# A change to a kernel

A Trainium2 kernel in Tile for eight cores. Each change is traced through the code before it is run; then its result is given, and at the end why.

## The inputs

From the reference program:

~~~python
kernel_name = 'mk_vit_tower_d1_tok_img512_r4_0a3ec5'
~~~

The reference program's inputs, by name, type and shape, before any split over the cores:

~~~text
x: bfloat16 [64, 3, 224, 224]
L0_tok_w: bfloat16 [128, 768]
L0_tok_b: bfloat16 [128]
L0_attn_Wq: bfloat16 [512, 128]
L0_attn_Wkv: bfloat16 [1024, 128]
L0_attn_Wo: bfloat16 [128, 512]
L0_ffn_router_w: bfloat16 [11, 128]
L0_ffn_W1: bfloat16 [6, 128, 341]
L0_ffn_b1: bfloat16 [6, 341]
L0_ffn_W2: bfloat16 [6, 341, 128]
L0_ffn_b2: bfloat16 [6, 128]
~~~

## The kernel

This version passes the check below.

~~~python
from contextlib import ExitStack
import concourse.bass as bass
import concourse.tile as tile
from concourse import mybir
from concourse.replica_groups import PhysicalAddress, get_dma_mask_from_physical, logical_to_physical_core_id
BF = mybir.dt.bfloat16
F32 = mybir.dt.float32
I32 = mybir.dt.int32
ET = mybir.EngineType
U32 = mybir.dt.uint32
AF = mybir.ActivationFunctionType
OP = mybir.AluOpType
AX = mybir.AxisListType
PARTS = [(6,), (5, 1), (4, 2), (4, 1, 1), (3, 3), (3, 2, 1), (3, 1, 1, 1), (2, 2, 2),
         (2, 2, 1, 1), (2, 1, 1, 1, 1), (1, 1, 1, 1, 1, 1)]
GROUP = [list(range(8))]
def input_shard_spec():
    return {"x": (None, None, "core_a", "core_b")}
def kernel(tc, ins, outs):
    nc = tc.nc
    ins = {k: v[:] for k, v in ins.items()}
    x = ins["x"]
    out = outs[0][:]
    es = ExitStack()
    def bc(ap, dim, n):
        shp = list(ap.shape)
        shp[dim] = n
        return ap.broadcast_to(shp)
    def after(inst, gate):
        tc.add_manual_dep(inst.ins, gate.ins.name,
                          mybir.DependencyInfo(mybir.DependencyClass.NoSync, mybir.DependencyReason.DATA),
                          reason="one table load")
    with es:
        con = es.enter_context(tc.sbuf_pool(name="con", bufs=1))
        wk = es.enter_context(tc.sbuf_pool(name="wk", bufs=2))
        big = es.enter_context(tc.psum_pool(name="big", bufs=3))
        sm = es.enter_context(tc.psum_pool(name="sm", bufs=2))
        pid = nc.sync.partition_id()
        hb = pid % 2
        xs = con.tile([128, 2, 64, 112], BF, name="xs")
        nc.scalar.preload_act_table_set("natural_log_exp_and_others")
        wt = con.tile([128, 1024], BF, name="wt")
        nc.scalar.dma_start(out=wt[:, 0:768], in_=ins["L0_tok_w"])
        def load(c, hf, s, r, w0, w1, d0):
            p0 = hf * 64 + c * 16
            nc.sync.dma_start(out=xs[p0:p0 + 16, s, :, d0:d0 + w1 - w0],
                              in_=x[:, c, bass.ds(hb * 64 + r * 16, 16), w0:w1].rearrange("b h w -> h b w"))
        for c in range(3):
            load(c, 0, 0, 0, 0, 64, 0)
            load(c, 0, 1, 1, 0, 64, 0)
        bt = con.tile([128, 128], BF, name="bt")
        nc.scalar.dma_start(out=bt[:], in_=bc(ins["L0_tok_b"].unsqueeze(0), 0, 128))
        wq = con.tile([128, 4, 128], BF, name="wq")
        nc.sync.dma_start(out=wq[:], in_=ins["L0_attn_Wq"].rearrange("(p c) d -> p c d", c=4))
        wkv = con.tile([128, 8, 128], BF, name="wkv")
        nc.sync.dma_start(out=wkv[:], in_=ins["L0_attn_Wkv"].rearrange("(p c) d -> p c d", c=8))
        wo = con.tile([128, 512], BF, name="wo")
        nc.sync.dma_start(out=wo[:], in_=ins["L0_attn_Wo"])
        for c in range(3):
            p0 = 64 + c * 16
            load(c, 1, 0, 2, 0, 64, 0)
            nc.sync.dma_start(out=xs[p0:p0 + 16, 1, :, 0:16],
                              in_=x[:, c, 48:64, 48:64].rearrange("b h w -> h b w"))
            nc.sync.dma_start(out=xs[p0:p0 + 16, 1, :, 16:64],
                              in_=x[:, c, 48:64, bass.ds(hb * 64, 48)].rearrange("b h w -> h b w"))
        for c in range(3):
            load(c, 0, 0, 0, 64, 112, 64)
            load(c, 0, 1, 1, 64, 112, 64)
            load(c, 1, 0, 2, 64, 96, 64)
            load(c, 1, 1, 2, 96, 112, 64)
        rw = con.tile([16, 128], BF, name="rw")
        nc.sync.dma_start(out=rw[0:11], in_=ins["L0_ffn_router_w"])
        w1s, w2s, b1s = [], [], []
        SLOT = {0: [(0, 0)], 1: [(0, 1)], 2: [(0, 2), (1, 3)], 3: [(1, 4)], 4: [(1, 5)],
                5: [(1, 6), (2, 7)], 6: [(2, 8)], 7: [(2, 9)]}
        for g in range(2):
            b1r = con.tile([8, 128], BF, name=f"b1r_{g}")
            fb = ins["L0_ffn_b1"][3 * g:3 * g + 3].rearrange("e f -> (e f)")
            nc.vector.memset(b1r[:], 0.0)
            nc.sync.dma_start(out=b1r[0:7], in_=fb[0:896].rearrange("(t p) -> t p", p=128))
            nc.sync.dma_start(out=b1r[7:8, 0:127], in_=fb[896:1023].unsqueeze(0))
            b1s.append(b1r)
        b2b = con.tile([128, 6, 128], BF, name="b2b")
        for g in range(2):
            w1 = con.tile([128, 1024], BF, name=f"w1_{g}")
            nc.vector.memset(w1[:, 1023:1024], 0.0)
            nc.sync.dma_start(out=w1[:, 0:1023].rearrange("p (e f) -> p e f", e=3),
                              in_=ins["L0_ffn_W1"][3 * g:3 * g + 3].rearrange("e d f -> d e f"))
            w2 = con.tile([128, 10, 128], BF, name=f"w2_{g}")
            nc.vector.memset(w2[:, 2:4], 0.0)
            nc.vector.memset(w2[:, 6:8], 0.0)
            nc.vector.memset(w2[:, 9], 0.0)
            f2 = ins["L0_ffn_W2"][3 * g:3 * g + 3].rearrange("e f d -> (e f) d")
            nc.sync.dma_start(out=w2[:, 0:2], in_=f2[0:256].rearrange("(t p) d -> p t d", p=128))
            nc.sync.dma_start(out=w2[0:85, 2], in_=f2[256:341])
            nc.sync.dma_start(out=w2[85:128, 3], in_=f2[341:384])
            nc.sync.dma_start(out=w2[:, 4:6], in_=f2[384:640].rearrange("(t p) d -> p t d", p=128))
            nc.sync.dma_start(out=w2[0:42, 6], in_=f2[640:682])
            nc.sync.dma_start(out=w2[42:128, 7], in_=f2[682:768])
            nc.sync.dma_start(out=w2[:, 8], in_=f2[768:896])
            nc.sync.dma_start(out=w2[0:127, 9], in_=f2[896:1023])
            if g == 0:
                nc.sync.dma_start(out=b2b[:], in_=bc(ins["L0_ffn_b2"].unsqueeze(0), 0, 128))
            w1s.append(w1)
            w2s.append(w2)
        ident = con.tile([128, 128], BF, name="ident")
        nc.gpsimd.memset(ident[:], 0.0)
        nc.gpsimd.affine_select(out=ident[:], in_=ident[:], pattern=[[-1, 128]], compare_op=OP.not_equal,
                                fill=1.0, base=0, channel_multiplier=1)
        nc.vector.memset(wt[:, 768:1024], 0.0)
        mask = con.tile([128, 2, 64], BF, name="mask")
        nc.gpsimd.memset(mask[:], 0.0)
        for tr in range(2):
            sg = 1 if tr else -1
            for X in range(2):
                v = mask[X * 64:X * 64 + 64, tr]
                nc.gpsimd.affine_select(out=v, in_=v, pattern=[[sg, 64]], compare_op=OP.is_ge,
                                        fill=-8.0e6, base=0, channel_multiplier=-sg)
        sel = con.tile([128, 8, 64], BF, name="sel")
        for X in range(2):
            nc.vector.tensor_copy(
                out=sel[X * 64:X * 64 + 64],
                in_=bc(ident[X * 64:X * 64 + 64, X * 64:X * 64 + 8].unsqueeze(2), 2, 64))
        pw = con.tile([128, 11, 6], F32, name="pw")
        nc.vector.memset(pw[:], 0.0)
        for i, p in enumerate(PARTS):
            j = 0
            while j < len(p):
                k = j
                while k < len(p) and p[k] == p[j]:
                    k += 1
                nc.vector.memset(pw[:, i, j:k], p[j] / 6.0)
                j = k
        iota = con.tile([128, 11], F32, name="iota")
        nc.gpsimd.iota(iota[:], pattern=[[1, 11]], base=0, channel_multiplier=0,
                       allow_small_or_imprecise_dtypes=True)
        onesb = con.tile([128, 1], BF, name="onesb")
        nc.vector.memset(onesb[:], 1.0)
        one0 = con.tile([128, 128], BF, name="one0")
        nc.vector.memset(one0[:], 0.0)
        nc.vector.memset(one0[0:1], 1.0)
        epsb = con.tile([128, 1], F32, name="epsb")
        nc.vector.memset(epsb[:], 1e-5)
        mpads = []
        for i in range(2):
            mp = con.tile([128, 128], BF, name=f"mpad{i}")
            nc.vector.memset(mp[:], 0.0)
            mpads.append(mp)
        h2 = con.tile([128, 16, 128], F32, name="h2")
        y2T = con.tile([128, 2048], BF, name="y2T")
        nc.gpsimd.memset(h2[:, 13:16], 0.0)
        nc.gpsimd.memset(h2[64:128, 12], 0.0)
        nc.gpsimd.memset(y2T[:, 1600:2048], 0.0)
        vs = con.tile([128, 13, 8, 65], BF, name="vs")
        nc.vector.memset(vs[:, :, :, 64:65], 1.0)
        wtT = con.tile([128, 16, 128], BF, name="wtT")
        pt = big.tile([128, 2048], BF, name="pt", tag="big")
        for pwi in range(16):
            ap = wt[:].rearrange("p (c h w) -> p (c h) w", c=4, h=16)[:, :, pwi]
            for hf in range(2):
                nc.tensor.transpose(pt[hf * 64:hf * 64 + 64, pwi * 128:(pwi + 1) * 128], ap, ident[:])
        warm = big.tile([128, 1024], F32, name="warm", tag="big")
        for i in range(8):
            nc.tensor.matmul(warm[:, (i % 2) * 512:(i % 2) * 512 + 512], lhsT=ident[:], rhs=wt[:, 0:512],
                             start=True, stop=True)
        wtTf = wtT[:].rearrange("p a b -> p (a b)")
        nc.vector.tensor_copy(out=wtTf[:, 0:1024], in_=pt[:, 0:1024])
        nc.scalar.copy(out=wtTf[:, 1024:2048], in_=pt[:, 1024:2048])
        qkvT = con.tile([128, 12, 128], BF, name="qkvT")
        woT = con.tile([128, 4, 128], BF, name="woT")
        rwT = con.tile([128, 2, 16], BF, name="rwT")
        b1T = con.tile([128, 2, 8], F32, name="b1T")
        def prep_qkv():
            pt2 = big.tile([128, 2048], BF, name="pt2", tag="big")
            for c in range(12):
                nc.tensor.transpose(pt2[:, c * 128:(c + 1) * 128], wq[:, c] if c < 4 else wkv[:, c - 4], ident[:])
            q2 = qkvT[:].rearrange("p a b -> p (a b)")
            src_q = pt2[:, 0:512].rearrange("d (c p) -> d c p", c=4)
            src_kv = pt2[:, 512:1536].rearrange("d (c p) -> d c p", c=8)
            nc.vector.tensor_copy(out=q2[:, 0:512].rearrange("d (p c) -> d c p", c=4), in_=src_q)
            nc.scalar.copy(out=q2[:, 512:1024].rearrange("d (p c) -> d c p", c=8), in_=src_kv[:, :, 0:64])
            nc.vector.tensor_copy(out=q2[:, 1024:1536].rearrange("d (p c) -> d c p", c=8), in_=src_kv[:, :, 64:128])
        def prep_wo():
            pt3 = sm.tile([128, 1024], BF, name="pt3", tag="sm")
            for c in range(4):
                nc.tensor.transpose(pt3[:, c * 128:(c + 1) * 128], wo[:, c * 128:(c + 1) * 128], ident[:])
            nc.vector.tensor_copy(out=woT[:].rearrange("p a b -> p (a b)"), in_=pt3[:, 0:512])
        def prep_small():
            pt4 = sm.tile([128, 1024], BF, name="pt4", tag="sm")
            nc.tensor.transpose(pt4[:, 0:11], rw[0:11, :], ident[0:11, 0:11])
            for g in range(2):
                nc.tensor.transpose(pt4[:, 16 + 8 * g:24 + 8 * g], b1s[g][:], ident[0:8, 0:8])
            nc.vector.tensor_copy(out=rwT[:, 0, 0:11], in_=pt4[:, 0:11])
            nc.vector.tensor_scalar(out=rwT[:, 1, 0:11], in0=pt4[:, 0:11], scalar1=0.5, scalar2=None, op0=OP.mult)
            nc.vector.tensor_copy(out=b1T[:].rearrange("p a b -> p (a b)"), in_=pt4[:, 16:32])
        hs = con.tile([128, 13, 128], F32, name="hs")
        yT = con.tile([128, 1664], BF, name="yT")
        qT = con.tile([128, 4, 1600], BF, name="qT")
        kT = con.tile([128, 4, 1600], BF, name="kT")
        chunks = [(0, 4), (4, 8), (8, 12), (12, 13)]
        ach = [(2 * g, min(2 * g + 2, 13)) for g in range(7)]
        def npart(pos):
            return 64 if pos == 12 else 128
        gates = []
        def ln_a(src, p0, p1, nm, dve=False, pool=False):
            n = p1 - p0
            P = npart(p0)
            st = wk.tile([128, 4, 6], F32, name="st" + nm)
            mv = wk.tile([128, 4, 2], F32, name="mv" + nm)
            for i in range(n):
                nc.vector.bn_stats(out=st[0:P, i], in_=src[0:P, p0 + i])
                nc.vector.bn_aggr(out=mv[0:P, i], in_=st[0:P, i])
            rs = wk.tile([128, 4], F32, name="rs" + nm)
            if dve:
                v = wk.tile([128, 4], F32, name="lnv")
                vh = wk.tile([128, 4], F32, name="lnvh")
                t = wk.tile([128, 4], F32, name="lnt")
                it = wk.tile([128, 4], I32, name="lni")
                y0 = wk.tile([128, 4], I32, name="lny")
                nc.vector.tensor_scalar(out=v[0:P, 0:n], in0=mv[0:P, 0:n, 1], scalar1=1e-5, scalar2=None, op0=OP.add)
                nc.vector.tensor_scalar(out=it[0:P, 0:n], in0=v[0:P, 0:n].bitcast(I32), scalar1=1, scalar2=None,
                                        op0=OP.logical_shift_right)
                nc.vector.tensor_scalar(out=vh[0:P, 0:n], in0=v[0:P, 0:n], scalar1=-0.5, scalar2=None, op0=OP.mult)
                nc.vector.tensor_scalar(out=y0[0:P, 0:n], in0=it[0:P, 0:n], scalar1=-1.0, scalar2=float(0x5f3759df),
                                        op0=OP.mult, op1=OP.add)
                y = y0[0:P, 0:n].bitcast(F32)
                for _ in range(2):
                    nc.vector.tensor_tensor(out=t[0:P, 0:n], in0=vh[0:P, 0:n], in1=y, op=OP.mult)
                    nc.vector.tensor_tensor(out=t[0:P, 0:n], in0=t[0:P, 0:n], in1=y, op=OP.mult)
                    nc.vector.scalar_tensor_tensor(out=rs[0:P, 0:n], in0=t[0:P, 0:n], scalar=1.5, in1=y,
                                                   op0=OP.add, op1=OP.mult)
                    y = rs[0:P, 0:n]
            else:
              nc.scalar.activation(rs[0:P, 0:n], mv[0:P, 0:n, 1], AF.Ln, bias=epsb[0:P])
              gates.append(nc.scalar.activation(rs[0:P, 0:n], rs[0:P, 0:n], AF.Exp, scale=-0.5))
            nb = wk.tile([128, 4], F32, name="nb" + nm)
            nc.vector.scalar_tensor_tensor(out=nb[0:P, 0:n], in0=mv[0:P, 0:n, 0], scalar=-1.0, in1=rs[0:P, 0:n],
                                           op0=OP.mult, op1=OP.mult)
            ybs = []
            for i in range(n):
                yb = wk.tile([128, 128], BF, name="yb" + nm, bufs=8)
                ybs.append(yb)
                if i % 2 == 0 or dve:
                    (nc.gpsimd if pool else nc.vector).tensor_scalar(out=yb[0:P], in0=src[0:P, p0 + i], scalar1=mv[0:P, i, 0:1],
                                            scalar2=rs[0:P, i:i + 1], op0=OP.subtract, op1=OP.mult)
                else:
                    nc.scalar.activation(yb[0:P], src[0:P, p0 + i], AF.Identity, scale=rs[0:P, i:i + 1],
                                         bias=nb[0:P, i:i + 1])
            return ybs
        def ln_b(ybs, dstT, p0, p1, dve=False):
            n = p1 - p0
            P = npart(p0)
            ps = sm.tile([128, 512], BF, name="lnps", tag="sm")
            for i in range(n):
                nc.tensor.transpose(ps[:, i * 128:i * 128 + P], ybs[i][0:P], ident[0:P, 0:P])
            w = n * 128 if P == 128 else 64
            (nc.vector.tensor_copy if dve else nc.scalar.copy)(out=dstT[:, p0 * 128:p0 * 128 + w], in_=ps[:, 0:w])
        def tok_lhs(pos, pwi):
            hf = HF[pos]
            xv = xs[hf * 64:hf * 64 + 48]
            if pos == 12:
                return xv[:, 0, :, 80 + pwi]
            col = (0, 1, 2, 3, 0, 1, 2, 3, 4, 5, 6, 4)[pos]
            return xv.rearrange("p s b w -> p (s b) w")[:, :, col * 16 + pwi]
        HF = (0, 0, 0, 0, 1, 1, 1, 1, 0, 0, 0, 1, 1)
        def estep(*poss):
            AB = big.tile([128, 2, 512], F32, name="emb", tag="big")
            for pwi in range(16):
                for pos in poss:
                    hf = HF[pos]
                    nc.tensor.matmul(AB[0:npart(pos), hf, 0:128], lhsT=tok_lhs(pos, pwi),
                                     rhs=wtT[hf * 64:hf * 64 + 48, pwi], start=(pwi == 0), stop=(pwi == 15))
            for pos in poss:
                P = npart(pos)
                nc.vector.tensor_tensor(out=hs[0:P, pos], in0=AB[0:P, HF[pos], 0:128], in1=bt[0:P], op=OP.add)
        def qk_mm(ci, split=False):
            p0, p1 = ach[ci]
            c0 = p0 * 128
            w = 64 if p0 == 12 else 256
            for dst, b0 in ((qT, 0), (kT, 4)):
                ps = big.tile([128, 4, 256], F32, name="qkps", tag="big")
                for j in range(4):
                    nc.tensor.matmul(ps[:, j, 0:w], lhsT=qkvT[:, b0 + j], rhs=yT[:, c0:c0 + w], start=True, stop=True)
                if split:
                    nc.scalar.copy(out=dst[:, 0:2, c0:c0 + w], in_=ps[:, 0:2, 0:w])
                    nc.vector.tensor_copy(out=dst[:, 2:4, c0:c0 + w], in_=ps[:, 2:4, 0:w])
                else:
                    nc.scalar.copy(out=dst[:, :, c0:c0 + w], in_=ps[:, :, 0:w])
        def v_mm(ci):
            p0, p1 = ach[ci]
            for pos in range(p0, p1):
                P = npart(pos)
                ps = sm.tile([128, 512], F32, name="vps", tag="sm")
                nc.tensor.matmul(ps[0:P], lhsT=yT[:, pos * 128:pos * 128 + P],
                                 rhs=qkvT[:, 8:12].rearrange("p a b -> p (a b)"), start=True, stop=True)
                eng = nc.vector.tensor_copy if pos % 2 == 0 else nc.scalar.copy
                eng(out=vs[0:P, pos, :, 0:64], in_=ps[0:P].rearrange("p (h d) -> p h d", h=8))
        def attention(gi):
            poss = [2 * gi, 2 * gi + 1] if gi < 6 else [12]
            nt = len(poss)
            Xs = [0, 1] if gi < 6 else [0]
            P = 64 * len(Xs)
            def masks(dst, tr, gate=None):
                for pi in range(2):
                    for X in Xs:
                        mm = nc.tensor.matmul(dst[X * 64:X * 64 + 64, pi, 0:nt].rearrange("p a b c -> p (a b) c"),
                                              lhsT=ident[pi * 64:pi * 64 + 64, pi * 64:pi * 64 + 64],
                                              rhs=bc(mask[pi * 64:pi * 64 + 64, tr].unsqueeze(1), 1, nt * 4),
                                              start=True, stop=False)
                        if gate is not None:
                            after(mm, gate)
            def prod(dst, a, b, fin):
                for ti, pos in enumerate(poss):
                    for c in range(4):
                        for X in Xs:
                            for pi in range(2):
                                cols = slice(pos * 128 + X * 64, pos * 128 + X * 64 + 64)
                                nc.tensor.matmul(dst[X * 64:X * 64 + 64, pi, ti, c],
                                                 lhsT=a[pi * 64:pi * 64 + 64, c, cols],
                                                 rhs=b[pi * 64:pi * 64 + 64, c, cols], start=False,
                                                 stop=(fin and ti == nt - 1 and c == 3))
            S = big.tile([128, 2, 2, 4, 64], F32, name="S", tag="big")
            masks(S, 0)
            prod(S, qT, kT, True)
            mp = mpads[gi % 2]
            nc.vector.tensor_reduce(out=mp[0:P].rearrange("p (a b) -> p a b", a=2)[:, :, 0:nt * 4],
                                    in_=S[0:P, :, 0:nt].rearrange("p a b c d -> p a (b c) d"),
                                    axis=AX.X, op=OP.max, negate=True)
            yield
            mps = sm.tile([128, 128], BF, name="mps", tag="sm")
            nc.tensor.transpose(mps[:, 0:P], mp[0:P], ident[0:P, 0:P])
            mT = wk.tile([128, 128], BF, name="mT")
            cp = nc.vector.tensor_copy(out=mT[:, 0:P], in_=mps[:, 0:P])
            yield
            ST = big.tile([128, 2, 2, 4, 64], F32, name="ST", tag="big")
            masks(ST, 1, cp)
            prod(ST, kT, qT, False)
            for ti, pos in enumerate(poss):
                for c in range(4):
                    for X in Xs:
                        for pi in range(2):
                            nc.tensor.matmul(ST[X * 64:X * 64 + 64, pi, ti, c],
                                             lhsT=sel[pi * 64:pi * 64 + 64, ti * 4 + c],
                                             rhs=mT[pi * 64:pi * 64 + 64, X * 64:X * 64 + 64],
                                             start=False, stop=(ti == nt - 1 and c == 3))
            PT = wk.tile([128, 2, 2, 4, 64], BF, name="PT")
            gates.append(nc.scalar.activation(PT[0:P, :, 0:nt].rearrange("p a b c d -> p a (b c) d"),
                                              ST[0:P, :, 0:nt].rearrange("p a b c d -> p a (b c) d"),
                                              AF.Exp, scale=0.125))
            yield
            ons = []
            for ti, pos in enumerate(poss):
                O = big.tile([128, 2, 512], F32, name="O", tag="big")
                def pv(X, pi):
                    for c in range(4):
                        yield (O[X * 64:X * 64 + 64, pi, c * 65:c * 65 + 65], PT[X * 64:X * 64 + 64, pi, ti, c],
                               vs[X * 64:X * 64 + 64, pos, 2 * c + pi])
                seq = []
                if len(Xs) == 2:
                    for a, b in zip(pv(0, 0), pv(1, 1)):
                        seq += [a, b]
                    for a, b in zip(pv(1, 0), pv(0, 1)):
                        seq += [a, b]
                else:
                    seq = list(pv(0, 0)) + list(pv(0, 1))
                for o_, l_, r_ in seq:
                    nc.tensor.matmul(o_, lhsT=l_, rhs=r_, start=True, stop=True)
                Ov = O[0:P, :, 0:260].rearrange("p a (c e) -> p a c e", e=65)
                rz = wk.tile([128, 2, 4], F32, name="rz")
                nc.vector.reciprocal(out=rz[0:P], in_=Ov[:, :, :, 64])
                on = wk.tile([128, 4, 2, 64], BF, name="on", bufs=4)
                nc.vector.tensor_tensor(out=on[0:P].rearrange("p c a d -> p a c d"), in0=Ov[:, :, :, 0:64],
                                        in1=bc(rz[0:P].unsqueeze(3), 3, 64), op=OP.mult)
                ons.append(on)
            yield
            oTs = []
            for ti, pos in enumerate(poss):
                ops = sm.tile([128, 512], BF, name="ops", tag="sm")
                for c in range(4):
                    nc.tensor.transpose(ops[:, c * 128:c * 128 + P], ons[ti][0:P, c].rearrange("p a d -> p (a d)"),
                                        ident[0:P, 0:P])
                oT = wk.tile([128, 4, 128], BF, name="oT", bufs=4)
                (nc.vector.tensor_copy if gi == 5 else nc.scalar.copy)(
                    out=oT[:, :, 0:P], in_=ops[:].rearrange("p (c t) -> p c t", c=4)[:, :, 0:P])
                oTs.append(oT)
            yield
            at = sm.tile([128, 2, 128], F32, name="at", tag="sm")
            for ti, pos in enumerate(poss):
                for c in range(4):
                    nc.tensor.matmul(at[0:P, ti], lhsT=oTs[ti][:, c, 0:P], rhs=woT[:, c],
                                     start=(c == 0), stop=(c == 3))
            nc.vector.tensor_tensor(out=h2[0:P, poss[0]:poss[0] + nt], in0=at[0:P, 0:nt],
                                    in1=hs[0:P, poss[0]:poss[0] + nt], op=OP.add)
            yield
        lg4 = con.tile([128, 4, 16], F32, name="lg4")
        nc.vector.memset(lg4[:], 0.0)
        def logits(ci):
            p0, p1 = chunks[ci]
            lgp = sm.tile([128, 16], F32, name="lgp", tag="sm")
            items = [(pos, X) for pos in range(p0, p1) for X in range(npart(pos) // 64)]
            for n, (pos, X) in enumerate(items):
                shared = pos == 4 and X == 1
                c0 = pos * 128 + X * 64
                for dup in range(2):
                    nc.tensor.matmul(lgp[dup * 64:dup * 64 + 64, 0:11], lhsT=y2T[:, c0:c0 + 64],
                                     rhs=rwT[:, 1 if shared else 0, 0:11], start=(n == 0), stop=(n == len(items) - 1))
            nc.vector.tensor_copy(out=lg4[:, ci, 0:11], in_=lgp[:, 0:11])
        gen, yb1, yb2 = {}, {}, {}
        def st(g):
            if g not in gen:
                gen[g] = attention(g)
            next(gen[g])
        def la(ci):
            yb1[ci] = ln_a(hs, *ach[ci], "a", pool=ci >= 3)
        def lb(ci):
            ln_b(yb1[ci], yT, *ach[ci])
        def l2a(ci):
            yb2[ci] = ln_a(h2, *chunks[ci], "b", ci == 2, ci != 2)
        def l2b(ci):
            ln_b(yb2[ci], y2T, *chunks[ci], ci == 2)
        ob = con.tile([128, 13, 128], BF, name="ob")
        def f1(g, ci, f2_):
            p0, p1 = chunks[ci]
            c0 = p0 * 128
            w = 64 if p0 == 12 else (p1 - p0) * 128
            ps = big.tile([128, 2, 512], F32, name="f1ps", tag="big")
            for j in range(2):
                f = f2_ * 2 + j
                nc.tensor.matmul(ps[:, j, 0:w], lhsT=w1s[g][:, f * 128:(f + 1) * 128], rhs=y2T[:, c0:c0 + w],
                                 start=True, stop=True)
            for j in range(2):
                f = f2_ * 2 + j
                nc.scalar.activation(gts[g][f][:, c0:c0 + w], ps[:, j, 0:w], AF.Gelu, bias=b1T[:, g, f:f + 1])
        def f2_mm(g, ci, e, ps, first=True, last=True):
            p0, p1 = chunks[ci]
            P = npart(p0)
            nc.tensor.matmul(ps, lhsT=one0[:, 0:P], rhs=bc(b2b[:, 3 * g + e].unsqueeze(1), 1, p1 - p0),
                             start=first, stop=False)
            ks = [(f, s) for f in range(8) for (ee, s) in SLOT[f] if ee == e]
            for i in range(p1 - p0):
                for n_, (f, s) in enumerate(ks):
                    nc.tensor.matmul(ps[:, i], lhsT=gts[g][f][:, (p0 + i) * 128:(p0 + i) * 128 + P],
                                     rhs=w2s[g][:, s], start=False,
                                     stop=(last and i == p1 - p0 - 1 and n_ == len(ks) - 1))
        SL = ((0, 1, 2, 3), (7, 8, 9, 10), (4, 5, 6, 11), (12,))
        def f2_ev(g, ci, e, ps, last=False):
            p0, p1 = chunks[ci]
            P = npart(p0)
            for i0, i1 in (((0, 3), (3, 4)) if last and ci == 2 else ((0, p1 - p0),)):
                dst = ob[0:P, SL[ci][i0]:SL[ci][i0] + i1 - i0] if last else h2[0:P, p0 + i0:p0 + i1]
                nc.vector.scalar_tensor_tensor(
                    out=dst, in0=ps[:, i0:i1], scalar=we[0:P, 3 * g + e:3 * g + e + 1], in1=h2[0:P, p0 + i0:p0 + i1],
                    op0=OP.mult, op1=OP.add)
        def bank_sm():
            t = sm.tile([128, 4, 128], F32, name="f2ps", tag="sm")
            return t[:]
        def bank_big():
            t = big.tile([128, 2, 4, 128], F32, name="f2pb", tag="big")
            return t[:, 0], t[:, 1]
        def f2_small(g):
            ps = bank_sm()[0:64]
            for e in range(3):
                f2_mm(g, 3, e, ps[:, e:e + 1], e == 0, e == 2)
            for e in range(3):
                f2_ev(g, 3, e, ps[:, e:e + 1], e == 2)
        gtt = con.tile([128, 8, 1600], BF, name="gtt")
        gts = [[gtt[:, f] for f in range(8)], [qT[:, f] for f in range(4)] + [kT[:, f] for f in range(4)]]
        we = con.tile([128, 6], F32, name="we")
        with tc.manual_schedule(engines={ET.PE}):
            estep(0)
            estep(1)
            la(0)
            prep_qkv()
            estep(2, 4)
            lb(0)
            qk_mm(0, True)
            estep(3, 5)
            st(0)
            la(1)
            v_mm(0)
            prep_wo()
            st(0)
            la(2)
            lb(1)
            st(0)
            qk_mm(1)
            st(1)
            estep(6, 8)
            st(0)
            estep(7, 9)
            v_mm(1)
            lb(2)
            la(3)
            st(1)
            qk_mm(2)
            st(1)
            st(0)
            st(2)
            st(0)
            estep(12)
            st(1)
            v_mm(2)
            lb(3)
            la(6)
            st(2)
            qk_mm(3)
            st(2)
            st(1)
            st(3)
            st(1)
            l2a(0)
            estep(10, 11)
            st(2)
            v_mm(3)
            lb(6)
            la(4)
            st(3)
            qk_mm(6)
            st(3)
            st(2)
            st(6)
            st(2)
            lb(4)
            st(3)
            v_mm(6)
            la(5)
            st(6)
            qk_mm(4)
            st(6)
            st(3)
            st(4)
            st(3)
            l2a(1)
            lb(5)
            st(6)
            v_mm(4)
            l2b(0)
            st(4)
            qk_mm(5)
            st(4)
            st(6)
            st(5)
            st(6)
            l2a(3)
            prep_small()
            logits(0)
            st(4)
            v_mm(5)
            l2b(1)
            st(5)
            st(5)
            st(4)
        with tc.manual_schedule(engines={ET.PE, ET.Activation}):
            pre = nc.scalar.preload_act_table_set("gelu_and_others")
            for gt_ in gates:
                after(pre, gt_)
            f1(0, 0, 0)
            st(4)
            st(5)
            logits(1)
            f1(0, 0, 1)
            st(5)
            l2b(3)
            f1(0, 0, 2)
            st(5)
            l2a(2)
            logits(3)
            f1(0, 0, 3)
            f1(0, 1, 0)
            f1(0, 1, 1)
            f1(0, 1, 2)
            l2b(2)
            f1(0, 1, 3)
            logits(2)
            for k in range(4):
                f1(0, 3, k)
            lg = con.tile([128, 16], F32, name="lg")
            nc.vector.tensor_reduce(out=lg[:], in_=lg4[:].rearrange("p c f -> p f c"), axis=AX.X, op=OP.add)
            lga = con.tile([128, 8, 16], F32, name="lga")
            with tc.collective(replica_groups=GROUP, shared_outs=[lga[:]], sems=1) as cc:
                (recv,) = cc.sems
                inc = cc.remote_dma_broadcast_einops(lga[:], lg[:], remote_sem=recv, repeat="R p f -> S p R f")
                cc.wait_inc(recv, inc, acquire=[lga[:]])
            ls = con.tile([128, 16], F32, name="ls")
            nc.vector.tensor_reduce(out=ls[:], in_=lga[:].rearrange("p r f -> p f r"), axis=AX.X, op=OP.add)
            m8 = con.tile([128, 8], F32, name="m8")
            i8 = con.tile([128, 8], U32, name="i8")
            nc.vector.max(out=m8[:], in_=ls[:, 0:11])
            nc.vector.max_index(out=i8[:], in_max=m8[:], in_values=ls[:, 0:11])
            i8f = con.tile([128, 8], F32, name="i8f")
            nc.vector.tensor_copy(out=i8f[:], in_=i8[:])
            dl = con.tile([128, 1], F32, name="dl")
            nc.vector.tensor_tensor(out=dl[:], in0=m8[:, 0:1], in1=m8[:, 1:2], op=OP.subtract)
            th = con.tile([128, 1], F32, name="th")
            nc.scalar.activation(th[:], dl[:], AF.Tanh, scale=0.5 / 196.0)
            q0 = [bank_sm(), bank_sm()]
            f2_mm(0, 0, 0, q0[0])
            f1(0, 2, 0)
            f2_mm(0, 0, 1, q0[1])
            f1(0, 2, 1)
            q0.append(None)
            q0[2], q10 = bank_big()
            f2_mm(0, 0, 2, q0[2])
            f1(0, 2, 2)
            f2_mm(0, 1, 0, q10)
            f1(0, 2, 3)
            w12 = con.tile([128, 2], F32, name="w12")
            nc.vector.tensor_scalar(out=w12[:, 0:1], in0=th[:], scalar1=0.5, scalar2=0.5, op0=OP.mult, op1=OP.add)
            nc.vector.tensor_scalar(out=w12[:, 1:2], in0=th[:], scalar1=-0.5, scalar2=0.5, op0=OP.mult, op1=OP.add)
            oh = con.tile([128, 2, 11], F32, name="oh")
            for k in range(2):
                nc.vector.tensor_scalar(out=oh[:, k], in0=iota[:], scalar1=i8f[:, k:k + 1], scalar2=w12[:, k:k + 1],
                                        op0=OP.is_equal, op1=OP.mult)
            sw = con.tile([128, 11], F32, name="sw")
            nc.vector.tensor_tensor(out=sw[:], in0=oh[:, 0], in1=oh[:, 1], op=OP.add)
            we6 = con.tile([128, 6, 11], F32, name="we6")
            nc.vector.tensor_tensor(out=we6[:], in0=pw[:].rearrange("p a e -> p e a"),
                                    in1=bc(sw[:].unsqueeze(1), 1, 6), op=OP.mult)
            nc.vector.tensor_reduce(out=we[:], in_=we6[:], axis=AX.X, op=OP.add)
            nc.vector.scalar_tensor_tensor(out=we[:], in0=we[:], scalar=1e-6, in1=we[:], op0=OP.is_gt, op1=OP.mult)
            any_ = con.tile([128, 1], BF, name="any_")
            nc.vector.tensor_reduce(out=any_[:], in_=we[:, 3:6], axis=AX.X, op=OP.max)
            nps = sm.tile([128, 16], F32, name="nps", tag="sm")
            nc.tensor.matmul(nps[0:1, 0:1], lhsT=any_[:], rhs=onesb[:], start=True, stop=True)
            need_i = con.tile([1, 1], I32, name="need_i")
            nc.vector.tensor_scalar(out=need_i[:], in0=nps[0:1, 0:1], scalar1=0.0, scalar2=None, op0=OP.is_gt)
            for e in range(3):
                f2_ev(0, 0, e, q0[e])
            f2_ev(0, 1, 0, q10)
            need = nc.values_load(need_i[0:1, 0:1], min_val=0, max_val=1)
            with tc.If(need != 0, preferred_fallthrough_block=True):
                with tc.For_i(0, 4, 1) as ci:
                    for k in range(4):
                        ps = big.tile([128, 2, 512], F32, name="r1ps", tag="big")
                        for j in range(2):
                            f = 2 * k + j
                            nc.tensor.matmul(ps[:, j], lhsT=w1s[1][:, f * 128:(f + 1) * 128],
                                             rhs=y2T[:, bass.ds(ci * 512, 512)], start=True, stop=True)
                        for j in range(2):
                            f = 2 * k + j
                            nc.scalar.activation(gts[1][f][:, 0:512], ps[:, j], AF.Gelu, bias=b1T[:, 1, f:f + 1])
                    bk = [*bank_big(), bank_sm()]
                    for e in range(3):
                        f2_mm(1, 0, e, bk[e])
                        hv = h2[:, bass.ds(ci * 4, 4)]
                        nc.vector.scalar_tensor_tensor(out=hv, in0=bk[e], scalar=we[:, 3 + e:4 + e], in1=hv,
                                                       op0=OP.mult, op1=OP.add)
        img = [con.tile([128, 8, 2, n, 128], BF, name=f"img{n}") for n in (4, 3)]
        def even(a, h, k):
            return a * 4 + 2 * h + k
        def pieces(stage, r):
            a, q, h = r // 4, (r // 2) % 2, r % 2
            lo, hi = ob[0:64], ob[64:128]
            up, dn = img[stage][0:64, :, q], img[stage][64:128, :, q]
            if stage == 0:
                out_ = [(up[:, even(a, h, 0), 0:4], lo[:, 0:4]),
                        (dn[:, a * 3 + 2 * h, 0:4], hi[:, 0:4]),
                        (up[:, even(a, h, 1), 0:4], lo[:, 7:11])]
                if h == 0:
                    out_ += [(dn[:, a * 3 + 1, 0:3], hi[:, 8:11]), (dn[:, a * 3 + 1, 3:4], hi[:, 7:8])]
                return out_
            out_ = [(up[:, even(a, h, 0), 0:3], lo[:, 4:7]),
                    (dn[:, a * 3 + 2 * h, 0:3], hi[:, 4:7]),
                    (up[:, even(a, h, 1), 0:2], lo[:, 11:13]),
                    (up[:, even(a, h, 1), 2:3], hi[:, 11:12])]
            if h == 1:
                out_.insert(0, (dn[:, a * 3 + 1, 0:3], hi[:, 8:11]))
            return out_
        def send(cc, stage):
            for arm in tc.SwitchCoreId([ET.Pool]):
                me = arm.logical % 8
                def phys(r):
                    return logical_to_physical_core_id(arm.logical - me + r, arm.node_id_4)
                pa = PhysicalAddress.from_phys(phys(0), node_id=arm.node_id_4)
                for dst, src in pieces(stage, me):
                    cc.remote_dma(dst.rearrange("p n d -> p (n d)"), src.rearrange("p n d -> p (n d)"),
                                  remote_sem=cc.sems[stage], pid=pa.pnc, routing_id=pa.rid,
                                  dma_engine_mask=get_dma_mask_from_physical(phys(me), phys(0)))
                if me == 0:
                    total = sum(len(pieces(stage, r)) * bin(get_dma_mask_from_physical(phys(r), phys(0))).count("1")
                                for r in range(8))
                    cc.wait_inc(cc.sems[stage], total, acquire=[img[stage][:]])
        def stores(stage):
            v = out.rearrange("b (a hh q w) d -> b a hh q (w d)", a=2, hh=7, q=2)
            w0, w1 = ((0, 512), (512, 896))[stage]
            for arm in tc.SwitchCoreId([ET.SP, ET.Activation]):
                if arm.logical % 8 == 0:
                    for par in range(2):
                        n = 4 - par
                        for a in range(2):
                            for q in range(2):
                                src = img[stage][par * 64:par * 64 + 64, a * n:a * n + n, q]
                                (nc.sync, nc.scalar)[q].dma_start(out=v[:, a, par::2, q, w0:w1],
                                                                  in_=src.rearrange("p h w d -> p h (w d)"))
        with tc.collective(replica_groups=GROUP, shared_outs=[img[0][:], img[1][:]], sems=2) as cc:
            with tc.manual_schedule(engines={ET.PE}):
                nc.vector.tensor_copy(out=ob[:, 0:4], in_=h2[:, 0:4])
                q1 = bank_big()
                for e in (1, 2):
                    f2_mm(0, 1, e, q1[e - 1])
                    f2_ev(0, 1, e, q1[e - 1], e == 2)
                send(cc, 0)
                stores(0)
                f2_small(0)
                q2 = [*bank_big(), bank_sm()]
                for e in range(3):
                    f2_mm(0, 2, e, q2[e])
                    f2_ev(0, 2, e, q2[e], e == 2)
            send(cc, 1)
            stores(1)
~~~

## The check

Each version is built for the chip and then run in the instruction-level simulator with its race detector on. The run must end, and the outputs must be finite and agree with the reference within bounds. A version can fail by a data race, a semaphore race, a deadlock, NaN or inf, wrong values, a read of memory that it has not written, or a refusal by the build. The simulator fills memory that was never written with NaN and refuses most reads of bytes that still belong to an earlier tile. Tile gives a tile its slot at its first write; tiles of one tag take their slots in the order in which the code first writes them, while other ready work may be reordered; a deadlock over slots is found when the kernel is built.

## Change 1, to the kernel above

~~~diff
--- before.py
+++ after.py
@@ -431,16 +431,17 @@
             for j in range(2):
                 f = f2_ * 2 + j
                 nc.scalar.activation(gts[g][f][:, c0:c0 + w], ps[:, j, 0:w], AF.Gelu, bias=b1T[:, g, f:f + 1])
-        def f2_mm(g, ci, e, ps, first=True, last=True):
+        def f2_mm(g, ci, e, ps, first=True, last=True, bias=False):
             p0, p1 = chunks[ci]
             P = npart(p0)
-            nc.tensor.matmul(ps, lhsT=one0[:, 0:P], rhs=bc(b2b[:, 3 * g + e].unsqueeze(1), 1, p1 - p0),
-                             start=first, stop=False)
+            if bias:
+                nc.tensor.matmul(ps, lhsT=one0[:, 0:P], rhs=bc(b2b[:, 3 * g + e].unsqueeze(1), 1, p1 - p0),
+                                 start=True, stop=False)
             ks = [(f, s) for f in range(8) for (ee, s) in SLOT[f] if ee == e]
             for i in range(p1 - p0):
                 for n_, (f, s) in enumerate(ks):
                     nc.tensor.matmul(ps[:, i], lhsT=gts[g][f][:, (p0 + i) * 128:(p0 + i) * 128 + P],
-                                     rhs=w2s[g][:, s], start=False,
+                                     rhs=w2s[g][:, s], start=(first and not bias and i == 0 and n_ == 0),
                                      stop=(last and i == p1 - p0 - 1 and n_ == len(ks) - 1))
         SL = ((0, 1, 2, 3), (7, 8, 9, 10), (4, 5, 6, 11), (12,))
         def f2_ev(g, ci, e, ps, last=False):
@@ -471,72 +472,72 @@
             estep(1)
             la(0)
             prep_qkv()
-            estep(2, 4)
             lb(0)
             qk_mm(0, True)
+            prep_wo()
+            estep(2, 4)
+            st(0)
             estep(3, 5)
+            la(1)
+            la(2)
             st(0)
-            la(1)
             v_mm(0)
-            prep_wo()
             st(0)
-            la(2)
             lb(1)
+            qk_mm(1, True)
+            estep(6, 8)
+            st(1)
             st(0)
-            qk_mm(1)
+            v_mm(1)
+            lb(2)
+            qk_mm(2)
             st(1)
-            estep(6, 8)
+            st(1)
             st(0)
             estep(7, 9)
-            v_mm(1)
-            lb(2)
             la(3)
-            st(1)
-            qk_mm(2)
-            st(1)
-            st(0)
             st(2)
             st(0)
-            estep(12)
             st(1)
             v_mm(2)
             lb(3)
-            la(6)
+            qk_mm(3)
             st(2)
-            qk_mm(3)
             st(2)
             st(1)
             st(3)
+            estep(12)
+            la(6)
             st(1)
             l2a(0)
-            estep(10, 11)
             st(2)
+            la(4)
             v_mm(3)
             lb(6)
-            la(4)
+            qk_mm(6)
             st(3)
-            qk_mm(6)
             st(3)
             st(2)
             st(6)
+            estep(10, 11)
+            la(5)
             st(2)
-            lb(4)
             st(3)
             v_mm(6)
-            la(5)
+            lb(4)
+            qk_mm(4)
             st(6)
-            qk_mm(4)
             st(6)
             st(3)
             st(4)
             st(3)
             l2a(1)
-            lb(5)
             st(6)
             v_mm(4)
             l2b(0)
+            lb(5)
+            qk_mm(5)
             st(4)
-            qk_mm(5)
             st(4)
             st(6)
             st(5)
@@ -568,10 +569,13 @@
             f1(0, 0, 3)
             f1(0, 1, 0)
             f1(0, 1, 1)
+            qa = bank_big()
+            f2_mm(0, 0, 0, qa[0])
             f1(0, 1, 2)
+            f2_mm(0, 0, 1, qa[1])
             l2b(2)
+            logits(2)
             f1(0, 1, 3)
-            logits(2)
             for k in range(4):
                 f1(0, 3, k)
             lg = con.tile([128, 16], F32, name="lg")
@@ -593,17 +597,10 @@
             nc.vector.tensor_tensor(out=dl[:], in0=m8[:, 0:1], in1=m8[:, 1:2], op=OP.subtract)
             th = con.tile([128, 1], F32, name="th")
             nc.scalar.activation(th[:], dl[:], AF.Tanh, scale=0.5 / 196.0)
-            q0 = [bank_sm(), bank_sm()]
-            f2_mm(0, 0, 0, q0[0])
             f1(0, 2, 0)
-            f2_mm(0, 0, 1, q0[1])
             f1(0, 2, 1)
-            q0.append(None)
-            q0[2], q10 = bank_big()
-            f2_mm(0, 0, 2, q0[2])
-            f1(0, 2, 2)
-            f2_mm(0, 1, 0, q10)
-            f1(0, 2, 3)
+            qs = [bank_sm(), bank_sm()]
+            f2_mm(0, 0, 2, qs[0])
             w12 = con.tile([128, 2], F32, name="w12")
             nc.vector.tensor_scalar(out=w12[:, 0:1], in0=th[:], scalar1=0.5, scalar2=0.5, op0=OP.mult, op1=OP.add)
             nc.vector.tensor_scalar(out=w12[:, 1:2], in0=th[:], scalar1=-0.5, scalar2=0.5, op0=OP.mult, op1=OP.add)
@@ -620,13 +617,30 @@
             nc.vector.scalar_tensor_tensor(out=we[:], in0=we[:], scalar=1e-6, in1=we[:], op0=OP.is_gt, op1=OP.mult)
             any_ = con.tile([128, 1], BF, name="any_")
             nc.vector.tensor_reduce(out=any_[:], in_=we[:, 3:6], axis=AX.X, op=OP.max)
-            nps = sm.tile([128, 16], F32, name="nps", tag="sm")
+            bsum = con.tile([128, 128], F32, name="bsum")
+            nc.vector.tensor_scalar(out=bsum[:], in0=b2b[:, 0], scalar1=we[:, 0:1], scalar2=None, op0=OP.mult)
+            for e in (1, 2):
+                nc.vector.scalar_tensor_tensor(out=bsum[:], in0=b2b[:, e], scalar=we[:, e:e + 1], in1=bsum[:],
+                                               op0=OP.mult, op1=OP.add)
+            for ci in (0, 1, 3, 2):
+                p0, p1 = chunks[ci]
+                P = npart(p0)
+                (nc.gpsimd if ci else nc.vector).tensor_tensor(
+                    out=h2[0:P, p0:p1], in0=h2[0:P, p0:p1], in1=bc(bsum[0:P].unsqueeze(1), 1, p1 - p0), op=OP.add)
+            f2_ev(0, 0, 0, qa[0])
+            f2_ev(0, 0, 1, qa[1])
+            f1(0, 2, 2)
+            f2_mm(0, 1, 0, qs[1])
+            nps = big.tile([128, 1024], F32, name="nps", tag="big")
             nc.tensor.matmul(nps[0:1, 0:1], lhsT=any_[:], rhs=onesb[:], start=True, stop=True)
             need_i = con.tile([1, 1], I32, name="need_i")
             nc.vector.tensor_scalar(out=need_i[:], in0=nps[0:1, 0:1], scalar1=0.0, scalar2=None, op0=OP.is_gt)
-            for e in range(3):
-                f2_ev(0, 0, e, q0[e])
-            f2_ev(0, 1, 0, q10)
+            f1(0, 2, 3)
+            q1 = bank_big()
+            f2_mm(0, 1, 1, q1[0])
+            f2_mm(0, 1, 2, q1[1])
+            f2_ev(0, 1, 0, qs[1])
+            f2_ev(0, 1, 1, q1[0])
             need = nc.values_load(need_i[0:1, 0:1], min_val=0, max_val=1)
             with tc.If(need != 0, preferred_fallthrough_block=True):
                 with tc.For_i(0, 4, 1) as ci:
@@ -639,30 +653,28 @@
                         for j in range(2):
                             f = 2 * k + j
                             nc.scalar.activation(gts[1][f][:, 0:512], ps[:, j], AF.Gelu, bias=b1T[:, 1, f:f + 1])
-                    bk = [*bank_big(), bank_sm()]
                     for e in range(3):
-                        f2_mm(1, 0, e, bk[e])
+                        bk = {e: bank_big()[0]}
+                        f2_mm(1, 0, e, bk[e], bias=True)
                         hv = h2[:, bass.ds(ci * 4, 4)]
                         nc.vector.scalar_tensor_tensor(out=hv, in0=bk[e], scalar=we[:, 3 + e:4 + e], in1=hv,
                                                        op0=OP.mult, op1=OP.add)
-        img = [con.tile([128, 8, 2, n, 128], BF, name=f"img{n}") for n in (4, 3)]
-        def even(a, h, k):
-            return a * 4 + 2 * h + k
+        img = [con.tile([128, n, 2, w, 128], BF, name=f"img{i}") for i, (n, w) in enumerate(((4, 4), (4, 4), (8, 3)))]
         def pieces(stage, r):
             a, q, h = r // 4, (r // 2) % 2, r % 2
             lo, hi = ob[0:64], ob[64:128]
             up, dn = img[stage][0:64, :, q], img[stage][64:128, :, q]
             if stage == 0:
-                out_ = [(up[:, even(a, h, 0), 0:4], lo[:, 0:4]),
-                        (dn[:, a * 3 + 2 * h, 0:4], hi[:, 0:4]),
-                        (up[:, even(a, h, 1), 0:4], lo[:, 7:11])]
+                return [(up[:, 2 * a + h, 0:4], lo[:, 0:4]), (dn[:, 2 * a + h, 0:4], hi[:, 0:4])]
+            if stage == 1:
+                out_ = [(up[:, 2 * a + h, 0:4], lo[:, 7:11])]
                 if h == 0:
-                    out_ += [(dn[:, a * 3 + 1, 0:3], hi[:, 8:11]), (dn[:, a * 3 + 1, 3:4], hi[:, 7:8])]
+                    out_ += [(dn[:, a, 0:3], hi[:, 8:11]), (dn[:, a, 3:4], hi[:, 7:8])]
                 return out_
-            out_ = [(up[:, even(a, h, 0), 0:3], lo[:, 4:7]),
+            out_ = [(up[:, a * 4 + 2 * h, 0:3], lo[:, 4:7]),
                     (dn[:, a * 3 + 2 * h, 0:3], hi[:, 4:7]),
-                    (up[:, even(a, h, 1), 0:2], lo[:, 11:13]),
-                    (up[:, even(a, h, 1), 2:3], hi[:, 11:12])]
+                    (up[:, a * 4 + 2 * h + 1, 0:2], lo[:, 11:13]),
+                    (up[:, a * 4 + 2 * h + 1, 2:3], hi[:, 11:12])]
             if h == 1:
                 out_.insert(0, (dn[:, a * 3 + 1, 0:3], hi[:, 8:11]))
             return out_
@@ -682,29 +694,37 @@
                     cc.wait_inc(cc.sems[stage], total, acquire=[img[stage][:]])
         def stores(stage):
             v = out.rearrange("b (a hh q w) d -> b a hh q (w d)", a=2, hh=7, q=2)
-            w0, w1 = ((0, 512), (512, 896))[stage]
             for arm in tc.SwitchCoreId([ET.SP, ET.Activation]):
                 if arm.logical % 8 == 0:
-                    for par in range(2):
-                        n = 4 - par
+                    for q in range(2):
+                        todo = []
+                        im = img[stage][:, :, q].rearrange("p h w d -> p h (w d)")
                         for a in range(2):
-                            for q in range(2):
-                                src = img[stage][par * 64:par * 64 + 64, a * n:a * n + n, q]
-                                (nc.sync, nc.scalar)[q].dma_start(out=v[:, a, par::2, q, w0:w1],
-                                                                  in_=src.rearrange("p h w d -> p h (w d)"))
-        with tc.collective(replica_groups=GROUP, shared_outs=[img[0][:], img[1][:]], sems=2) as cc:
+                            if stage == 0:
+                                todo += [(v[:, a, par::4, q, 0:512], im[par * 64:par * 64 + 64, 2 * a:2 * a + 2])
+                                         for par in range(2)]
+                            elif stage == 1:
+                                todo.append((v[:, a, 2::4, q, 0:512], im[0:64, 2 * a:2 * a + 2]))
+                            else:
+                                todo += [(v[:, a, par::2, q, 512:896],
+                                          im[par * 64:par * 64 + 64, a * (4 - par):(a + 1) * (4 - par)])
+                                         for par in range(2)]
+                        if stage == 1:
+                            todo.append((v[:, :, 3, q, 0:512], im[64:128, 0:2]))
+                        for o_, i_ in todo:
+                            (nc.sync, nc.scalar)[q].dma_start(out=o_, in_=i_)
+        with tc.collective(replica_groups=GROUP, shared_outs=[i_[:] for i_ in img], sems=3) as cc:
             with tc.manual_schedule(engines={ET.PE}):
-                nc.vector.tensor_copy(out=ob[:, 0:4], in_=h2[:, 0:4])
-                q1 = bank_big()
-                for e in (1, 2):
-                    f2_mm(0, 1, e, q1[e - 1])
-                    f2_ev(0, 1, e, q1[e - 1], e == 2)
+                f2_ev(0, 0, 2, qs[0], True)
                 send(cc, 0)
                 stores(0)
+                f2_ev(0, 1, 2, q1[1], True)
+                send(cc, 1)
+                stores(1)
                 f2_small(0)
                 q2 = [*bank_big(), bank_sm()]
                 for e in range(3):
                     f2_mm(0, 2, e, q2[e])
                     f2_ev(0, 2, e, q2[e], e == 2)
-            send(cc, 1)
-            stores(1)
+            send(cc, 2)
+            stores(2)
~~~

### Trace

1. The diff, hunk by hunk.
   - `f2_mm` gains `bias=False`. The bias matmul into `ps` becomes optional, and `start` moves to the first weight matmul.
   - The first PE schedule reorders `estep`, `la`, `lb`, `qk_mm`, `v_mm`, `prep_wo` and `st` (tags "big", "sm"; `wk` tiles). `qk_mm(1)` becomes split.
   - `qa = bank_big()` is filled before the logits collective, and `logits(2)` moves up.
   - `q0`/`q10` go. `qs` (two "sm" tiles) takes (0,0,2) and later (0,1,0).
   - `bsum` (512 B) is added into `h2`. `nps` moves to "big", and `q1` is filled before the If.
   - In the loop, `bk` becomes one "big" tile per expert, with `bias=True`.
   - Two `img` tiles become three, with new `pieces`, `stores`, three semaphores and three sends.

2. `start=(first and not bias and i == 0 and n_ == 0)`. Does one start per bank suffice?
   - For (0,0,0), slots f=0,1,2 serve e=0. At i=0, f=0 the start clears the bits of the whole 2 KiB bank over all four quadrants and writes columns 0:128; f=1 and f=2 add.
   - At i=1, f=0 finds its bits clear and overwrites; i=3 does the same. The Trainium skill's PSUM page states this: `first_mm` clears the whole bank, and a later write with the bit clear overwrites. Every group uses disjoint columns.
   - In `f2_small`, `ps` is 64 partitions. e=0 starts, e=1 and e=2 pass `first=False` and write columns 128:256 and 256:384 with clear bits.
   - In the loop, `bias=True` starts with a matmul over all 512 columns, after which all weight matmuls add. Sums are right in each case.

3. The reordered prologue, by generator stage (S, mT, PT, O, oT, h2).
   - Group 0: its first three `st(0)` follow `qk_mm(0)`; the fourth follows `v_mm(0)`; the sixth comes after `estep(7, 9)`.
   - Group 1: `lb(1)`, `qk_mm(1, True)`, `st(1)`; its fourth stage follows `v_mm(1)`, and its sixth comes just before `l2a(0)`, which reads h2[0:4].
   - Group 2: fourth after `v_mm(2)`. Group 3: fourth after `v_mm(3)`, sixth before `l2a(1)`.
   - Group 6: two stages after `qk_mm(4)`, fourth after `v_mm(6)`, the fifth and sixth in the kept tail.
   - Group 4: first after `qk_mm(4)`, fourth after `v_mm(4)`. Group 5: first after `qk_mm(5)`.
   - Six calls remain for each group.
   - Producers: `la(1)` needs hs[2,3], from (2,4) and (3,5). `la(2)` needs 4,5, from the same two. `la(3)` needs 6,7, from (6,8) and (7,9). `la(4)` needs 8,9; `la(6)` follows `estep(12)`; `la(5)` follows `estep(10, 11)`. `woT` is made before any sixth stage. Each read has an earlier writer.

4. Can a `wk` tag or `mpads` block the PE order?
   - `la(1)` and `la(2)` together hold four of eight "yba" slots; `la(6)` plus `la(4)` hold three.
   - mT lives from stage 2 to 3 and PT from 3 to 4. st(1)#3 follows st(0)#4, and st(2)#3 follows st(1)#4.
   - `on` and `oT` have four slots with two tiles per group, and the groups' spans do not pile up beyond that.
   - `mpads[0]` passes 0, 2, 6, 4: st(2)#2 precedes st(6)#1, and st(6)#2 precedes st(4)#1.
   - "big" and "sm" tiles here are emptied by DVE or ACT with no later PE need. No cycle appears.

5. Slots around the collective: "big" has three slots of two banks, "sm" two of one bank, eight banks in all.
   - `qa` holds one big slot until `f2_ev(0, 0, 1, qa[1])`. f1(0,1,2), f1(0,1,3), f1(0,3,k), f1(0,2,0) and f1(0,2,1) run through the other two.
   - Does the evacuation of `qa` depend on PE work that needs its slot? `we` depends on `lga`, hence on `lg` and on `logits(0..3)`, all of which precede f1(0,2,0) on PE. The gelus of f1(0,2,0) follow `th` on ACT, and `th` needs only that same collective.
   - f1(0,2,2) takes a slot freed by a gelu or by `qa`.
   - "sm": lnps and lgp are freed, then `qs[0]`, then `qs[1]`; `nps` no longer wants an "sm" slot. No cycle.

6. Tiles that live across the If: `qs[0]` (one sm) and `q1` (one big, for `q1[1]`).
   - Inside, `r1ps` and `bk` need "big" only, with two slots left. Trip ci=0: r1ps k=0..3 alternate, freed by gelus; bk for e=0,1,2 alternate, freed by the DVE add. Trips 1 to 3 repeat.
   - The loop takes no "sm" slot. The sum in `qs[0]` and `q1[1]` is untouched, since slots are disjoint banks and the bits are cleared per bank.

7. The values in h2. Formerly each expert added we*(ps+b2). Now `bsum` = we0*b2_0 + we1*b2_1 + we2*b2_2 is added once per chunk.
   - `for ci in (0, 1, 3, 2)` covers positions 0:4, 4:8, 12 and 8:12 exactly once. Experts 3 to 5 keep the bias by `bias=True` with `3 * g + e`.
   - Chunk 0 experts: qa[0], qa[1] before the If, qs[0] after. Chunk 1: qs[1], q1[0] before, q1[1] after. Chunks 3 and 2: all three after.
   - Could the layer norm see the added bias? `l2a(2)` and the others were traced before, and Tile orders the later write behind their reads.
   - Legality: the GpSimd add has only SBUF operands, and the DVE `f2_ev` has one PSUM tensor. `we` is written before `bsum` reads it. `bsum` is written on all 128 partitions.

8. Bank conflicts: `q1[0]` may be read by DVE while PE fills `q1[1]`. The tile is [128,2,4,128] F32, 2 KiB per half, so these are different banks. The same holds for `qa`. `nps` writes one element and DVE reads that element after it.

9. Output placement.
   - Stage 0: `up[2a+h]` holds hh=4h and `dn[2a+h]` holds 4h+1. `par::4` over seven rows gives 0,4 and 1,5, two rows against `2a:2a+2`.
   - Stage 1: lo[7:11] goes to row 4h+2, and `2::4` gives 2,6. `dn[a]` is row 3 and is stored by `v[:, :, 3, q, 0:512]` from `im[64:128, 0:2]`, shapes [64,2,512] both.
   - The lower half of img1, indices 2 and 3, is never sent, and no store reads it.
   - Stage 2 keeps 4 and 3 rows per half, columns 512:896. Rows 0 to 6 are complete.
   - `ob` sources: 0:4 from (0,0,2), 7:11 from (0,1,2), then 4:7, 11 and 12 from the last block. hi reads never use slot 12, of which only 64 partitions are written.

10. Semaphores: `sems=3`, one per stage, so an arrival of stage 1 cannot meet the wait of stage 0. `total` sums `len(pieces(stage, r))` over all eight senders with the same masks; stage 1 gives 3 pieces for h=0 and 1 for h=1. Only core 0 waits, and no other core waits for core 0's later sends, so its Pool queue cannot block the arrivals.

11. Space: img was 16384+12288 bytes per partition and is now 8192+8192+12288, equal. `bsum` adds 512 bytes. Rough total of all tiles is about 197,000 of about 212,800 bytes, so it fits.

12. The riskiest new access is the read of `qs[0]` and `q1[1]` after the If. It closes on `bk = {e: bank_big()[0]}`, which leaves the loop two free big slots and no sm demand. No fault was found in the other places, so the forecast is that the version passes, with the remaining doubt on the scheduler's handling of PSUM tiles held across the loop.

Verdict before the run: it passes the check (chance of passing: 85 in 100).

### Result

The version deadlocked.

~~~text
concourse.bass_interp.DeadlockException: Deadlock detected!
Tile r1ps_2380 (needed by I-2367, BassTileConditionalBlock from kernel.py::645) is waiting for a slot of tag 'big' of pool 'big' (bufs=3); only 1 of that tag's slots is held (by f2pb_2322), but this control-flow block can't start until as many are free as its body uses.
If the tiles on a line above must be live at the same time, raise bufs= for their tag or give some of them another tag.
Core 0, ins I-2457, InstTensorScalarPtr from kernel.py::452 deadlocked waiting for instruction I-2448, InstTensorScalarPtr from kernel.py::660 to complete in instruction I-2457
Core 0, ins I-2458, BassTileSwitchBlock from kernel.py::682 deadlocked waiting for instruction I-2457, InstTensorScalarPtr from kernel.py::452 to complete in instruction I-2458
Core 0, ins I-3547, BassTileSwitchBlock from kernel.py::697 deadlocked waiting for instruction I-3238, InstRemoteWaitInc from kernel.py::694 to complete in instruction I-3547
Core 0, ins I-3547, BassTileSwitchBlock from kernel.py::697 deadlocked waiting for instruction I-2767, InstRemoteWaitInc from kernel.py::694 to complete in instruction I-3547
Core 0, ins I-3547, B
~~~

## Trying a fix

The first line says that the conditional block I-2367 needs slots of tag 'big' for r1ps_2380, while f2pb_2322 holds one of three. The body creates four r1ps and three f2pb tiles per trip, so it likely claims all three slots; step 6 counted two as enough. Before the block, qa is emptied and nps is read, but q1 stays: f2_ev(0, 1, 2, q1[1], True) comes after the block. That read likely waits behind the loop's writes of h2; the message shows this order for I-2457 (line 452), waiting for I-2448 (line 660). The change set this off by filling q1 before the If. One repair is to empty the big tile before it. The loop takes no 'sm' slot, so expert 2 fits qs[1], and experts 0 and 1 fit q1.

~~~diff
--- before.py
+++ after.py
@@ -631,5 +631,5 @@
             f2_ev(0, 0, 1, qa[1])
             f1(0, 2, 2)
-            f2_mm(0, 1, 0, qs[1])
+            f2_mm(0, 1, 2, qs[1])
             nps = big.tile([128, 1024], F32, name="nps", tag="big")
             nc.tensor.matmul(nps[0:1, 0:1], lhsT=any_[:], rhs=onesb[:], start=True, stop=True)
@@ -638,8 +638,8 @@
             f1(0, 2, 3)
             q1 = bank_big()
-            f2_mm(0, 1, 1, q1[0])
-            f2_mm(0, 1, 2, q1[1])
-            f2_ev(0, 1, 0, qs[1])
-            f2_ev(0, 1, 1, q1[0])
+            f2_mm(0, 1, 0, q1[0])
+            f2_mm(0, 1, 1, q1[1])
+            f2_ev(0, 1, 0, q1[0])
+            f2_ev(0, 1, 1, q1[1])
             need = nc.values_load(need_i[0:1, 0:1], min_val=0, max_val=1)
             with tc.If(need != 0, preferred_fallthrough_block=True):
@@ -719,5 +719,5 @@
                 send(cc, 0)
                 stores(0)
-                f2_ev(0, 1, 2, q1[1], True)
+                f2_ev(0, 1, 2, qs[1], True)
                 send(cc, 1)
                 stores(1)
~~~

Both halves of q1 are now read before the If, so all three big slots can be free at its start. Both sm slots stay held across it by qs, but the body asks for none, and both are read before f2_small takes one. Each expert is still added once, and no space is added. The doubt is a fault in the later sends or stores that the deadlock hid. Chance of passing: 86 in 100.

The patched version passed the check.

The pass confirms that the conditional block starts once no 'big' tile crosses it, and that two held 'sm' tiles do not stop it; the patched version was not run on a chip. The patch cures the fault for the check. All three sends and the early filling of `q1` stay. It gives something up: the read of expert 0 of chunk 1 now waits for a matmul group placed after `f1(0, 2, 3)`. No other place needs mending.

## Why change 1 failed

A control-flow block whose body is the first to write its tiles of a tag, as here, starts only when as many slots of that tag are free as its body uses (here all three); the first line of the message gives this rule. The runs bear it out: two free slots of "big" were too few, and three were enough.

A "big" tile held across the block is harmful here because its last read cannot move ahead of the block. `f2_ev` takes `in1` from `h2`, which the body writes through `hv` at a runtime index. The message prints this wait for I-2457, which is the read of `qs[0]`, since the block of the first send waits for it; by the code, the read of `q1[1]` has the same dependence.

Before the change, each `f2_ev` on `q0` and `q10` stood before `need`, so no PSUM tile crossed the If.

On a chip. The build stops while the instructions are being ordered, so no program exists and nothing reaches a chip.

The trace in hindsight. Step 6 went wrong. It saw that `q1[1]` lives across the If, then closed on "with two slots left" and let `r1ps` and `bk` alternate through them. That assumed that a block draws slots one at a time, as straight-line code does. Step 12 repeats the closing line.

Tile schedules everything inside an If as a discrete unit, and seven "big" tiles a trip against `bufs=3` should have raised the question. Step 6 also did not ask whether the late read depends on the block through `h2`. Its other half held: `qs[0]` may cross the If, and in the patched version both tiles of `qs` do.

Step 5's "No cycle" stopped short of the If. Step 11 gives about 197,000 bytes without the sum; its `img` figures, 28672 bytes before and after, recount correctly.

To carry over. When a change keeps a tile live across a control-flow block, compare the slots left in its tag with what the body uses, taking them as needed before the block starts. Then check whether anything keeps the tile's last use behind the block, such as a read of what the block writes.
